# Moving edge-index and duplicate-count buffers into the first layer's scope, keeping edge scores in one buffer, and deepening the ring of gathered rows

A Trainium2 kernel in raw Bass, reviewed for correctness before it was run.

## The reference

~~~python
import numpy as np
import jax
import jax.numpy as jnp
def _softmax(x, axis=-1):
    return jax.nn.softmax(x, axis=axis)
def _gelu(x):
    return jax.nn.gelu(x, approximate=True)
def _silu(x):
    return jax.nn.silu(x)
def _sigmoid(x):
    return jax.nn.sigmoid(x)
def _layernorm(x, axis=-1, eps=1e-05):
    m = jnp.mean(x, axis=axis, keepdims=True)
    v = jnp.var(x, axis=axis, keepdims=True)
    return (x - m) / jnp.sqrt(v + eps)
def _scatter_add(tgt, idx, src, axis=0):
    return tgt.at[idx].add(src)
def _segment_sum(src, seg, n):
    return jax.ops.segment_sum(src, seg, n)
kernel_name = 'mk_gnn_resnorm_d2_gnn_r32_663407'
def setup_inputs(seed: int=0):
    np.random.seed(seed)
    _w = jnp.asarray
    def _rec_inputs():
        import jax
        import jax.numpy as jnp
        _gk = jax.random.key(seed)
        x = -0.0002928 + 1 * jax.random.normal(jax.random.fold_in(_gk, 1), (3125, 256), jnp.float32)
        src = jax.random.randint(jax.random.fold_in(_gk, 2), (50000,), 0, 3125, jnp.int32)
        dst = jnp.minimum((3125 * jax.random.uniform(jax.random.fold_in(_gk, 3), (50000,)) ** 2.0).astype(jnp.int32), 99999)
        _o = jnp.argsort(dst, stable=True)
        src = src[_o]
        dst = dst[_o]
        edge_attr_128 = -1.52775e-05 + 0.999936 * jax.random.normal(jax.random.fold_in(_gk, 12), (50000, 128), jnp.float32)
        edge_weight = jax.random.uniform(jax.random.fold_in(_gk, 14), (50000,), jnp.float32, 0.0, 0.999998)
        return (x, src, dst, edge_attr_128, edge_weight)
    x, src, dst, edge_attr_128, edge_weight = _rec_inputs()
    def _L0_gnn_setup():
        import jax, jax.numpy as jnp
        import numpy as np
        N_NODES = 512
        N_EDGES = 8192
        D_NODE = 256
        D_EDGE = 128
        OUT_DIM = 256
        N_LAYERS = 3
        def _auto_mlp_dims(inp_dim, out_dim, n_layers):
            dims = np.logspace(np.log(inp_dim), np.log(out_dim), n_layers + 1, base=np.e)
            return [int(d) for d in np.round(dims)[1:]]
        def _segment_mean(data, seg, num_segments):
            s = jax.ops.segment_sum(data, seg, num_segments=num_segments, indices_are_sorted=True)
            c = jax.ops.segment_sum(jnp.ones((data.shape[0], 1), data.dtype), seg, num_segments=num_segments, indices_are_sorted=True)
            return s / jnp.maximum(c, 1.0)
        key = jax.random.key(seed)
        ks = jax.random.split(key, 12)
        n_embed = jax.random.normal(ks[0], (N_NODES, D_NODE), dtype=jnp.float32)
        e_embed = jax.random.normal(ks[1], (N_EDGES, D_EDGE), dtype=jnp.float32)
        senders = jnp.sort(jax.random.randint(ks[2], (N_EDGES,), 0, N_NODES))
        receivers = jax.random.randint(ks[3], (N_EDGES,), 0, N_NODES)
        dims = _auto_mlp_dims(2 * D_NODE, OUT_DIM, N_LAYERS)
        in_dims = [2 * D_NODE] + dims[:-1]
        params = {}
        for i, (di, do) in enumerate(zip(in_dims, dims)):
            params[f'W{i}'] = jax.random.normal(ks[4 + i], (di, do), dtype=jnp.float32) / np.sqrt(di)
            params[f'b{i}'] = jnp.zeros((do,), dtype=jnp.float32)
        params['Wg'] = jax.random.normal(ks[10], (D_EDGE, dims[-1]), dtype=jnp.float32) / np.sqrt(D_EDGE)
        return dict(n_embed=n_embed, e_embed=e_embed, senders=senders, receivers=receivers, **params)
    _L0_gnn_all = _L0_gnn_setup()
    _L0_gnn_in = {k: v for k, v in _L0_gnn_all.items() if k in ('W0', 'b0', 'W1', 'b1', 'W2', 'b2', 'Wg')}
    del _L0_gnn_all
    def _L1_gnn_setup():
        import jax, jax.numpy as jnp
        import numpy as np
        N_NODES = 50000
        N_EDGES = 25000
        IN_F = 256
        OUT_F = 64
        HEADS = 4
        NEG_SLOPE = 0.2
        key = jax.random.key(seed)
        ks = jax.random.split(key, 6)
        x = jax.random.normal(ks[0], (N_NODES, IN_F), dtype=jnp.float32)
        edge_index = jax.random.randint(ks[1], (2, N_EDGES), 0, N_NODES, dtype=jnp.int32)
        edge_weight = jax.random.uniform(ks[2], (N_EDGES,), dtype=jnp.float32)
        gain = float(np.sqrt(2.0 / (1.0 + NEG_SLOPE ** 2)))
        w_bound = gain * np.sqrt(6.0 / (IN_F + OUT_F))
        a_bound = gain * np.sqrt(6.0 / (OUT_F + 1))
        W = jax.random.uniform(ks[3], (HEADS, IN_F, OUT_F), minval=-w_bound, maxval=w_bound, dtype=jnp.float32)
        a_src = jax.random.uniform(ks[4], (HEADS, OUT_F, 1), minval=-a_bound, maxval=a_bound, dtype=jnp.float32)
        a_dst = jax.random.uniform(ks[5], (HEADS, OUT_F, 1), minval=-a_bound, maxval=a_bound, dtype=jnp.float32)
        return {'x': x, 'edge_index': edge_index, 'edge_weight': edge_weight, 'W': W, 'a_src': a_src, 'a_dst': a_dst}
    _L1_gnn_all = _L1_gnn_setup()
    _L1_gnn_in = {k: v for k, v in _L1_gnn_all.items() if k in ('W', 'a_src', 'a_dst')}
    del _L1_gnn_all
    return {'x': x, 'src': src, 'dst': dst, 'edge_attr_128': edge_attr_128, 'edge_weight': edge_weight, 'L0_gnn_W0': _L0_gnn_in['W0'], 'L0_gnn_b0': _L0_gnn_in['b0'], 'L0_gnn_W1': _L0_gnn_in['W1'], 'L0_gnn_b1': _L0_gnn_in['b1'], 'L0_gnn_W2': _L0_gnn_in['W2'], 'L0_gnn_b2': _L0_gnn_in['b2'], 'L0_gnn_Wg': _L0_gnn_in['Wg'], 'L1_gnn_W': _L1_gnn_in['W'], 'L1_gnn_a_src': _L1_gnn_in['a_src'], 'L1_gnn_a_dst': _L1_gnn_in['a_dst']}
def reference(x, src, dst, edge_attr_128, edge_weight, L0_gnn_W0, L0_gnn_b0, L0_gnn_W1, L0_gnn_b1, L0_gnn_W2, L0_gnn_b2, L0_gnn_Wg, L1_gnn_W, L1_gnn_a_src, L1_gnn_a_dst):
    import jax
    import jax.numpy as jnp
    def _L0_gnn_ref(n_embed, e_embed, senders, receivers, W0, b0, W1, b1, W2, b2, Wg):
        import jax, jax.numpy as jnp
        import numpy as np
        N_NODES = 512
        N_EDGES = 8192
        D_NODE = 256
        D_EDGE = 128
        OUT_DIM = 256
        N_LAYERS = 3
        def _auto_mlp_dims(inp_dim, out_dim, n_layers):
            dims = np.logspace(np.log(inp_dim), np.log(out_dim), n_layers + 1, base=np.e)
            return [int(d) for d in np.round(dims)[1:]]
        def _segment_mean(data, seg, num_segments):
            s = jax.ops.segment_sum(data, seg, num_segments=num_segments, indices_are_sorted=True)
            c = jax.ops.segment_sum(jnp.ones((data.shape[0], 1), data.dtype), seg, num_segments=num_segments, indices_are_sorted=True)
            return s / jnp.maximum(c, 1.0)
        h = jnp.concatenate([n_embed[senders], n_embed[receivers]], axis=-1)
        h = jnp.tanh(h @ W0 + b0)
        h = jnp.tanh(h @ W1 + b1)
        h = h @ W2 + b2
        h = h * (e_embed @ Wg)
        return _segment_mean(h, senders, n_embed.shape[0])
    def _L1_gnn_ref(x, edge_index, edge_weight, W, a_src, a_dst):
        import jax, jax.numpy as jnp
        import numpy as np
        N_NODES = 50000
        N_EDGES = 25000
        IN_F = 256
        OUT_F = 64
        HEADS = 4
        NEG_SLOPE = 0.2
        num_nodes = x.shape[0]
        h = jnp.einsum('ni,hio->hno', x, W)
        attn_src = jnp.einsum('hno,hod->hn', h, a_src)
        attn_dst = jnp.einsum('hno,hod->hn', h, a_dst)
        src_idx, dst_idx = (edge_index[0], edge_index[1])
        e = attn_src[:, src_idx] + attn_dst[:, dst_idx]
        e = jnp.where(e >= 0, e, NEG_SLOPE * e)
        e = e * edge_weight[None, :]
        e_exp = jnp.exp(e - jnp.max(e))
        denom = jax.ops.segment_sum(e_exp.T, dst_idx, num_segments=num_nodes).T
        alpha = e_exp / (denom[:, dst_idx] + 1e-10)
        msg = h[:, src_idx] * alpha[..., None]
        out = jax.vmap(lambda m: jax.ops.segment_sum(m, dst_idx, num_segments=num_nodes))(msg)
        return jnp.transpose(out, (1, 0, 2)).reshape(num_nodes, HEADS * OUT_F)
    edge_index = jnp.stack([src, dst])
    x = _layernorm(x + _L0_gnn_ref(x, edge_attr_128, src, dst, L0_gnn_W0, L0_gnn_b0, L0_gnn_W1, L0_gnn_b1, L0_gnn_W2, L0_gnn_b2, L0_gnn_Wg), axis=-1)
    x = _layernorm(x + _L1_gnn_ref(x, edge_index, edge_weight, L1_gnn_W, L1_gnn_a_src, L1_gnn_a_dst), axis=-1)
    return x
_drawn_inputs = setup_inputs
def setup_inputs(seed=0):
    import zlib
    import numpy as np
    out = dict(_drawn_inputs(seed))
    spreads = {'L0_gnn_b0': (0.0, 0.446), 'L0_gnn_b1': (0.0, 0.297), 'L0_gnn_b2': (0.0, 0.1)}
    factors = {}
    for name, (base, spread) in spreads.items():
        noise = np.random.default_rng([zlib.crc32(name.encode()), seed]).standard_normal(out[name].shape)
        drawn = base * np.exp(spread * noise) if base else spread * noise
        out[name] = jnp.asarray(drawn.astype(out[name].dtype))
    for name, factor in factors.items():
        out[name] = (out[name] * factor).astype(out[name].dtype)
    return out
~~~

## The kernel before

This version passed the check below.

Parts that the change does not touch are left out, as marked.

~~~python
import numpy as np
import concourse.bass as bass
from concourse import mybir
from concourse.alu_op_type import AluOpType as ALU
from contextlib import ExitStack
P = 128
BLOCKS_PER_GROUP = 4
TABLES = 2
Y_RING = 8
SUM_LAG = 3
NEG_SLOPE = 0.2
LN_EPS = 1e-5
DENOM_EPS = 1e-10
LOWEST = -3.0e38
def build_program(nc, xT, x, src_cols, dst_cols, src_row, dst_row, eT, w_cols,
                  W0, b0, W1, b1, W2, b2, Wg, Wcat, WcatT, a_src, a_dst, out):
    f32, f32r, bf16, i32 = mybir.dt.float32, mybir.dt.float32r, mybir.dt.bfloat16, mybir.dt.int32
    ACT, AX = mybir.ActivationFunctionType, mybir.AxisListType
    D, N = xT.shape
    E = src_row.shape[0]
    H0, H1, OUT = W0.shape[1], W1.shape[1], W2.shape[1]
    HEADS, HD = a_src.shape[0], a_src.shape[1]
    DK = D // P
    NT = -(-N // P)
    NB = -(-E // P)
    NG = -(-NB // BLOCKS_PER_GROUP)
    GE = BLOCKS_PER_GROUP * P
    NPAIR = -(-NB // 2)
# ... lines 29 to 31 left out
    KS = S1[2] + R1
# ... lines 33 to 35 left out
    AW = OUT + 2
    BW = OUT + HEADS
    TR = (NT + 1) * P
    TC = 5
    NC = -(-NT // TC)
    TQ = NT * HEADS
    RQ = 125
    QC = E // RQ
    WB = P
# ... lines 45 to 58 left out
    def edges_of_group(g):
        return min(GE, E - g * GE)
    def k1(c):
        return P if c < F1 else R1
# ... lines 63 to 68 left out
    with ctx:
        def sb(name, shape, dt=f32, scope=ctx):
            return scope.enter_context(nc.sbuf_tensor(name, shape, dt))
        def sem(name):
            return ctx.enter_context(nc.semaphore(name))
        TA = nc.dram_tensor("TA", [N, H0], f32).ap()
        TB = nc.dram_tensor("TB", [N, H0], f32).ap()
        HT = nc.dram_tensor("HT", [N, BW], f32).ap()
        ST = nc.dram_tensor("ST", [N, HEADS], f32).ap()
        RD = nc.dram_tensor("RD", [2, E], bf16).ap()
        accA = [nc.dram_tensor(f"accA{k}", [TR, AW], f32).ap() for k in range(TABLES)]
        accB = nc.dram_tensor("accB", [TR, BW], f32).ap()
        ident = sb("ident", [P, P])
        lower = sb("lower", [P, P])
        iota_row = sb("iota_row", [P, P])
        p_i = sb("p_i", [P, 1], i32)
        p_f = sb("p_f", [P, 1])
        trash = sb("trash", [P, 1])
        src_c = sb("src_c", [P, NB], i32)
        dst_c = sb("dst_c", [P, NB], i32)
        src_f = sb("src_f", [P, NB])
        dst_f = sb("dst_f", [P, NB])
        tile_c = sb("tile_c", [P, NB, 2], bf16)
        tile_row = sb("tile_row", [P, NT], bf16)
        src_t = sb("src_t", [P, NB])
        dst_rel = sb("dst_rel", [P, NB])
        dst_g = sb("dst_g", [NG, GE], i32)
        low_g = sb("low_g", [NG, 2])
        low_all = sb("low_all", [P, NG])
        dup = sb("dup", [P, NB])
        to_a = sb("to_a", [P, NB], i32)
        to_b = sb("to_b", [P, NG], i32)
        to_f = sb("to_f", [P, BLOCKS_PER_GROUP])
        w_c = sb("w_c", [P, NB])
        xn = sb("xn", [P, NT, D])
        mv = sb("mv", [P, NT, 2])
        std = sb("std", [P, NT])
        rstd = sb("rstd", [P, NT])
        shift = sb("shift", [P, NT])
        eps = sb("eps", [P, 1])
        zeros = sb("zeros", [P, BW])
        ystage = sb("ystage", [P, Y_RING, BW])
        bcast_i = sb("bcast_i", [P, 2, GE], i32)
        sa = ExitStack()
        W1h = sb("W1h", [P, F1, H1], f32r, sa)
        W1l = sb("W1l", [P, F1, H1], f32r, sa)
        W1s = sb("W1s", [KS, H1], f32r, sa)
        W2h = sb("W2h", [K2, C2, OUT], f32r, sa)
        W2l = sb("W2l", [K2, C2, OUT], f32r, sa)
        Wgh = sb("Wgh", [P, OUT], f32r, sa)
        Wgl = sb("Wgl", [P, OUT], f32r, sa)
        b1c = sb("b1c", [K2, C2], f32, sa)
        GAR, GBR = 3, 2
        sn = ExitStack()
        xTf = sb("xTf", [P, DK, N], f32, sn)
        xTh = sb("xTh", [P, DK, N], f32r, sn)
        xTl = sb("xTl", [P, DK, N], f32r, sn)
# ... lines 126 to 131 left out
        stB = sb("stB", [P, N0R, H0], f32, sn)
        idx_rows = sb("idx_rows", [RQ, 2, QC], i32, sn)
        rem_i = sb("rem_i", [RQ, 2, QC], i32, sn)
        tile_i = sb("tile_i", [P, NB, 2], i32, sn)
        iota_i = sb("iota_i", [P, P], i32, sn)
        rem_b = sb("rem_b", [RQ, 2, QC], bf16, sn)
        W1f = sb("W1f", [P, C1, H1], f32, sn)
# ... lines 139 to 141 left out
        GA = sb("GA", [P, GAR * BLOCKS_PER_GROUP, H0], f32, sa)
        GB = sb("GB", [P, GBR * BLOCKS_PER_GROUP, H0], f32, sa)
        h1f = sb("h1f", [P, C1, GE], f32, sa)
        h1h = sb("h1h", [P, 2, F1, GE], f32r, sa)
        h1l = sb("h1l", [P, 2, F1, GE], f32r, sa)
        h1s = sb("h1s", [KS, 2, GE], f32r, sa)
        h2f = sb("h2f", [K2, C2, GE], f32, sa)
        h2h = sb("h2h", [K2, 2, C2, GE], f32r, sa)
        h2l = sb("h2l", [K2, 2, C2, GE], f32r, sa)
        ef = sb("ef", [P, 2, GE], f32, sa)
        eh = sb("eh", [P, 2, GE], f32r, sa)
        el = sb("el", [P, 2, GE], f32r, sa)
        gate = sb("gate", [P, 2, 2, OUT], f32, sa)
        mf = sb("mf", [P, 2, 2, OUT], f32, sa)
        mh = sb("mh", [P, 2, 2, AW], f32r, sa)
        ml = sb("ml", [P, 2, 2, AW], f32r, sa)
        EQR = 3 * BLOCKS_PER_GROUP
        eqA = sb("eqA", [P, EQR, P], f32r, sa)
        eq_low = sb("eq_low", [P, 2, P], bf16, sa)
        sa.close()
        sc, s1, s2, s3 = ExitStack(), ExitStack(), ExitStack(), ExitStack()
        cinv = sb("cinv", [P, NT, HEADS], f32, sc)
        cden = sb("cden", [P, NT, HEADS], f32, sc)
        stats = sb("stats", [P, NT, 6], f32, sc)
        node = sb("node", [P, 2, TQ], f32, sc)
        node_rest = sb("node_rest", [P, 2, TQ], f32, sc)
        node_p = sb("node_p", [P, 3, 2, TQ], bf16, sc)
        score = sb("score", [P, NB, HEADS], f32, sc)
        score2 = sb("score2", [P, NB, HEADS], f32, sc)
        top = sb("top", [P, 2], f32, sc)
        top_all = sb("top_all", [P, 2], f32, sc)
        neg_top = sb("neg_top", [P, 1], f32, sc)
        low_row = sb("low_row", [NG, P], f32, sc)
        outside = sb("outside", [1, 1], i32, sc)
        TSR = 2
        tab = sb("tab", [P, TSR, TABLES, TC, BW], f32, s1)
        XTR = 4
        x1T = sb("x1T", [P, XTR, DK, P], f32, s1)
        Wc = sb("Wc", [P, DK, OUT + 2 * HEADS], f32, s1)
        WcT = sb("WcT", [P, DK, OUT], f32, s1)
        ablk = sb("ablk", [P, DK, 2 * HEADS], f32, s1)
        hst = sb("hst", [P, 4, BW], f32, s1)
        s1.close()
        HGR = 26
        Hg = sb("Hg", [P, HGR * BLOCKS_PER_GROUP, BW], f32, sc)
        SCORED = 22
        scored = sb("scored", [P, SCORED * BLOCKS_PER_GROUP, HEADS], f32, sc)
        LEAD = 4
        REMG = 2
        rem = sb("rem", [P, 2, 2, REMG * GE], bf16, s2)
        HOTR = 4
        hot = sb("hot", [P, HOTR, 2, GE], bf16, s2)
        own = sb("own", [P, 2, BLOCKS_PER_GROUP * 2 * NT], bf16, s2)
        picked = sb("picked", [P, 2, BLOCKS_PER_GROUP * 2 * TQ], f32, s2)
        s2.close()
        XBR = 3
        xb = sb("xb", [P, XBR, BLOCKS_PER_GROUP, BW], f32, s3)
        in_window = sb("in_window", [P, XBR, BLOCKS_PER_GROUP, P], f32, s3)
        eq_lowb = sb("eq_lowb", [P, P], f32, s3)
        to_u = sb("to_u", [P, 1], i32, s3)
        s3.close()
        sc.close()
        bank = [ctx.enter_context(nc.psum_tensor(f"bank{i}", [P, 512], f32)) for i in range(8)]
        PT, PL1, PG, P2, PY = bank[0:2], bank[2:4], bank[4], bank[5], bank[6:8]
        s_const = sem("s_const")
        s_dc = sem("s_dc")
        s_ldw = sem("s_ldw")
        s_ldx = [sem(f"s_ldx{i}") for i in range(4)]
        s_ldi = sem("s_ldi")
        s_rd = sem("s_rd")
        s_zero = sem("s_zero")
        s_w0 = sem("s_w0")
# ... lines 214 to 305 left out
        PARTS = 4
# ... lines 307 to 351 left out
        def _(dve):
# ... lines 353 to 373 left out
            for i in range(PARTS):
                dve.wait_ge(s_xh, i + 1)
                lo(xTl[:, :, part_cols(i)], xTf[:, :, part_cols(i)], xTh[:, :, part_cols(i)]).then_inc(s_xl, 1)
            dve.wait_ge(s_ldi, 16 * (5 + (E % GE > 0)))
            const(dve.tensor_copy(src_f[:, :], src_c[:, :]))
            const(dve.tensor_copy(dst_f[:, :], dst_c[:, :]))
# ... lines 380 to 434 left out
            def multiply(q):
# ... lines 436 to 440 left out
                dve.tensor_tensor(mf[0:n, q % 2, 0:k, :].rearrange("p i d -> p (i d)"), P2[0:n, 0:k * OUT],
                                  gate[0:n, q % 2, 0:k, :].rearrange("p i d -> p (i d)"), ALU.mult).then_inc(s_mul, 1)
            def gated_lo(q):
                k, n = len(blocks_of_pair(q)), rows_of_block(2 * q)
                dve.wait_ge(s_mh, q + 1)
                lo(ml[0:n, q % 2, 0:k, 0:OUT], mf[0:n, q % 2, 0:k, :], mh[0:n, q % 2, 0:k, 0:OUT]).then_inc(s_ml, 1)
            def equality(g, i):
                dve.wait_ge(s_bc[g % 2], 16 * (g // 2 + 1))
                for b in blocks_of_group(g)[2 * i:2 * i + 2]:
# ... lines 450 to 455 left out
                    if b >= 2:
                        dve.wait_ge(s_dup, b - 1)
                    dve.scalar_tensor_tensor(eq_low[0:n, b % 2, 0:n], same, src_f[0:n, b:b + 1], lower[0:n, 0:n],
                                             ALU.is_equal, ALU.mult, accum_out=dup[0:n, b:b + 1]).then_inc(s_dup, 1)
            def table_rows(g):
                dve.wait_ge(s_dup, blocks_of_group(g)[-1] + 1)
                runs = same_rows(blocks_of_group(g))
                if g >= 1:
# ... lines 464 to 520 left out
            def mean(rows, tiles, k, u):
# ... lines 522 to 529 left out
                for j, t in enumerate(tiles):
                    n = rows_of_tile(t)
                    dve.scalar_tensor_tensor(xn[0:n, t, :], rows[0:n, 0, j, 0:OUT], cinv[0:n, t, 0:1],
                                             xn[0:n, t, :], ALU.mult, ALU.add).then_inc(s_res, 1)
            def attention(rows, tiles, k, u):
                t0 = tiles[0]
# ... lines 536 to 541 left out
                dve.tensor_tensor(heads, heads, cinv[:, t0:t0 + k, :].unsqueeze(3).to_broadcast([P, k, HEADS, HD]),
                                  ALU.mult).then_inc(s_att, 1)
                dve.wait_ge(s_att, u - NC + 1)
                for j, t in enumerate(tiles):
# ... lines 546 to 556 left out
            if rest:
                const(dve.tensor_reduce(low_g[0:NG, 0:1], dst_g[0:NG, 0:rest], AX.X, ALU.min))
                const(dve.tensor_reduce(low_g[0:whole, 1:2], dst_g[0:whole, rest:GE], AX.X, ALU.min))
                const(dve.tensor_tensor(low_g[0:whole, 0:1], low_g[0:whole, 0:1], low_g[0:whole, 1:2], ALU.min))
            else:
                const(dve.tensor_reduce(low_g[:, 0:1], dst_g[:, :], AX.X, ALU.min))
            wait_stage_a(dve)
            dve.tensor_scalar(low_row[:, :], iota_row[0:NG, :], 0.0, low_g[:, 0:1], ALU.mult, ALU.add).then_inc(s_low, 1)
            const(dve.memset(ablk[:, :, :], 0.0), "ablk")
            const(dve.memset(node[:, :, :], 0.0), "node clear")
# ... lines 567 to 579 left out
                if g1 > g0:
                    v = slice(b0_, b0_ + (g1 - g0) * k)
                    const(dve.tensor_tensor(dst_rel[:, v].rearrange("p (g k) -> p g k", k=k),
                                            dst_f[:, v].rearrange("p (g k) -> p g k", k=k),
                                            low_all[:, g0:g1].unsqueeze(2).to_broadcast([P, g1 - g0, k]),
                                            ALU.subtract))
            dve.wait_ge(s_hc, NT)
            const(dve.tensor_copy(node_p[:, 0], node[:, :, :]))
            const(dve.tensor_tensor(node_rest[:, :, :], node[:, :, :], node_p[:, 0], ALU.subtract))
            const(dve.tensor_copy(node_p[:, 1], node_rest[:, :, :]))
            const(dve.tensor_tensor(node_p[:, 2], node_rest[:, :, :], node_p[:, 1], ALU.subtract), "node")
            const(dve.tensor_reduce(top[:, 1:2], dst_rel[:, :], AX.X, ALU.max))
            def one_hot(i):
                g, sides = b1_group(i), b1_sides(i)
                n, load = edges_of_group(g), i // REMG
                if i % REMG == 0:
                    dve.wait_ge(s_rem[load % 2], 16 * (load // 2 + 1))
                if i >= HOTR:
                    dve.wait_ge(s_O, i - HOTR + 1)
                a, v = (g % REMG) * GE, slice(sides[0], 2)
                dve.tensor_scalar(hot[:, i % HOTR, v, 0:n], rem[:, load % 2, v, a:a + n], p_f[:, :], None,
                                  ALU.is_equal).then_inc(s_hot, 1)
            def own_tile(i):
                m = len(b1_sides(i))
                if i >= 2:
                    dve.wait_ge(s_pick, i - 1)
                for run in same_rows(blocks_of_group(b1_group(i))):
                    n, b, k = rows_of_block(run[0]), run[0], len(run)
                    j = b % BLOCKS_PER_GROUP
                    last = dve.tensor_tensor(
                        own[0:n, i % 2, m * NT * j:m * NT * (j + k)].rearrange("p (b s t) -> p b s t", s=m, t=NT),
                        tile_row[0:n, :].unsqueeze(1).unsqueeze(1).to_broadcast([n, k, m, NT]),
                        tile_c[0:n, b:b + k, 2 - m:2].unsqueeze(3).to_broadcast([n, k, m, NT]), ALU.is_equal)
                last.then_inc(s_own, 1)
            def pick(i):
# ... lines 615 to 619 left out
                for k_bank, blocks in b1_banks(i):
                    for run in same_rows(blocks):
                        n, j, k = rows_of_block(run[0]), run[0] % BLOCKS_PER_GROUP, len(run)
                        a, u = (run[0] - blocks[0]) * m * TQ, k * m
                        last = dve.tensor_tensor(
                            picked[0:n, i % 2, m * TQ * j:m * TQ * (j + k)].rearrange("p (u t h) -> p u t h", t=NT, h=HEADS),
                            bank[k_bank][0:n, a:a + u * TQ].rearrange("p (u t h) -> p u t h", t=NT, h=HEADS),
                            own[0:n, i % 2, m * NT * j:m * NT * (j + k)].rearrange("p (u t) -> p u t", t=NT)
                            .unsqueeze(3).to_broadcast([n, u, NT, HEADS]), ALU.mult)
                last.then_inc(s_pick, 1)
            def edge_scores(i):
                m = len(b1_sides(i))
                dve.wait_ge(s_pick, i + 1)
                for run in same_rows(blocks_of_group(b1_group(i))):
                    n, b, k = rows_of_block(run[0]), run[0], len(run)
                    j = b % BLOCKS_PER_GROUP
                    last = dve.tensor_reduce(
                        score[0:n, b:b + k, :],
                        picked[0:n, i % 2, m * TQ * j:m * TQ * (j + k)].rearrange("p (b u h) -> p b h u", b=k, h=HEADS),
                        AX.X, ALU.add)
                last.then_inc(s_sc, 1)
# ... lines 641 to 649 left out
            dve.wait_ge(s_sc, NG)
            for g in range(HGR):
                dve.wait_ge(s_hg[g], group_arrivals(HGR, g))
            nb, sb_ = HGR * BLOCKS_PER_GROUP, SCORED * BLOCKS_PER_GROUP
            dve.tensor_tensor(score[:, 0:nb, :], score[:, 0:nb, :], Hg[:, :, OUT:BW], ALU.add).then_inc(s_sc, 1)
            dve.wait_ge(s_sg, 16 * sb_)
            dve.tensor_tensor(score[:, nb:nb + sb_, :], score[:, nb:nb + sb_, :], scored[:, :, :], ALU.add)\
                .then_inc(s_sc, 1)
            b2 = [0]
            def step(ins, name=None):
                b2[0] += 1
                ins.then_inc(s_b2, 1)
                dve.wait_ge(s_b2, b2[0])
                B2[name] = b2[0]
            dve.wait_ge(s_sc, NG + 2)
            runs = same_rows(range(NB))
            for run in runs:
                n, b, k = rows_of_block(run[0]), run[0], len(run)
                v = score[0:n, b:b + k, :]
                step(dve.scalar_tensor_tensor(score2[0:n, b:b + k, :], v, NEG_SLOPE, v, ALU.mult, ALU.max))
            if rows_of_block(NB - 1) < P:
                step(dve.memset(score[:, NB - 1, :], LOWEST))
            for run in runs:
                n, b, k = rows_of_block(run[0]), run[0], len(run)
                step(dve.tensor_tensor(score[0:n, b:b + k, :], score2[0:n, b:b + k, :],
                                       w_c[0:n, b:b + k].unsqueeze(2).to_broadcast([n, k, HEADS]), ALU.mult))
            step(dve.tensor_reduce(top[:, 0:1], score[:, :, :].rearrange("p b h -> p (b h)"), AX.X, ALU.max), "top")
            dve.wait_ge(s_top, 1)
            step(dve.tensor_scalar(neg_top[:, :], top_all[:, 0:1], -1.0, None, ALU.mult), "neg")
            step(dve.tensor_scalar(outside[:, :], top_all[0:1, 1:2], float(WB), None, ALU.is_ge), "outside")
            def weigh(o, rows, weights, n, k):
                return dve.tensor_tensor(o.rearrange("p k (h d) -> p k h d", d=HD),
                                         rows.rearrange("p k (h d) -> p k h d", d=HD),
                                         weights.unsqueeze(3).to_broadcast([n, k, HEADS, HD]), ALU.mult)
            dve.wait_ge(s_ex, 1)
            for g in range(NG):
                if g >= XBR:
                    dve.wait_ge(s_YB, g - XBR + 1)
                runs = same_rows(blocks_of_group(g))
                for run in runs:
                    n, b, k = rows_of_block(run[0]), run[0], len(run)
                    j = b % BLOCKS_PER_GROUP
                    last = dve.tensor_tensor(in_window[0:n, g % XBR, j:j + k, :],
                                             iota_row[0:n, :].unsqueeze(1).to_broadcast([n, k, WB]),
                                             dst_rel[0:n, b:b + k].unsqueeze(2).to_broadcast([n, k, WB]), ALU.is_equal)
                last.then_inc(s_win, 1)
                dve.wait_ge(s_hg[g % HGR], group_arrivals(HGR, g))
                for run in runs:
                    n, b, k = rows_of_block(run[0]), run[0], len(run)
                    j, r = b % BLOCKS_PER_GROUP, b % (HGR * BLOCKS_PER_GROUP)
                    last = weigh(xb[0:n, g % XBR, j:j + k, 0:OUT], Hg[0:n, r:r + k, 0:OUT], score2[0:n, b:b + k, :], n, k)
                last.then_inc(s_xb, 1)
            with if_outside(dve):
                dve.wait_ge(s_YB, NG)
                for run in same_rows(range(NB)):
                    n, b, k = rows_of_block(run[0]), run[0], len(run)
                    last = dve.scalar_tensor_tensor(
                        score[0:n, b:b + k, :], dst_rel[0:n, b:b + k].unsqueeze(2).to_broadcast([n, k, HEADS]),
                        float(WB), score2[0:n, b:b + k, :], ALU.is_ge, ALU.mult)
                last.then_inc(s_ukeep, 1)
                dve.wait_ge(s_ukeep, 1)
                dve.wait_ge(s_dup, NB)
                for b in range(NB):
                    n = rows_of_block(b)
                    dve.wait_ge(s_ubc, 16 * (b + 1))
                    if b >= 1:
                        dve.wait_ge(s_up, b)
                        dve.wait_ge(s_us, 16 * b)
                    same = bcast_i[0:n, 0, 0:n]
                    dve.tensor_scalar(in_window[0:n, 0, 0, 0:n], same, dst_f[0:n, b:b + 1], None, ALU.is_equal)\
                        .then_inc(s_ueq, 1)
                    dve.scalar_tensor_tensor(eq_lowb[0:n, 0:n], same, dst_f[0:n, b:b + 1], lower[0:n, 0:n],
                                             ALU.is_equal, ALU.mult, accum_out=dup[0:n, b:b + 1]).then_inc(s_udup, 1)
                    dve.wait_ge(s_udup, b + 1)
                    dve.tensor_scalar(to_f[0:n, 0:1], dst_f[0:n, b:b + 1], trash[0:n, :], None, ALU.subtract)\
                        .then_inc(s_utof, 1)
                    dve.wait_ge(s_utof, 2 * b + 1)
                    dve.scalar_tensor_tensor(to_f[0:n, 1:2], dup[0:n, b:b + 1], 0.0, to_f[0:n, 0:1],
                                             ALU.is_equal, ALU.mult).then_inc(s_utof, 1)
                    dve.wait_ge(s_utof, 2 * b + 2)
                    dve.tensor_scalar(to_u[0:n, :], to_f[0:n, 1:2], trash[0:n, :], None, ALU.add).then_inc(s_uto, 1)
                    dve.wait_ge(s_uto, b + 1)
                    dve.wait_ge(s_ug, 16 * (b + 1))
                    dve.tensor_copy(xb[0:n, 0, 0, OUT:BW], score[0:n, b, :])
                    weigh(xb[0:n, 0, 0:1, 0:OUT], Hg[0:n, 0:1, 0:OUT], score[0:n, b:b + 1, :], n, 1).then_inc(s_ux, 1)
            for c in range(NC):
                residual(c, NC + c, BW, attention)
                if c >= 1:
                    norm_factors(c - 1, NC + c - 1)
            norm_factors(NC - 1, 2 * NC - 1)
        @block.sync
        def _(sp):
            sp.dma_start(W0f[:, :, :], W0.rearrange("(k p) n -> p k n", p=P)).then_inc(s_w0, 16)
            for i in range(PARTS):
                sp.dma_start(xTf[:, :, part_cols(i)],
                             xT[:, part_cols(i)].rearrange("(k p) n -> p k n", p=P)).then_inc(s_ldx[i], 16)
            sp.dma_start(b0b[:, :], b0.partition_broadcast(P)).then_inc(s_b0, 16)
            sp.dma_start(src_c[:, :], src_cols).then_inc(s_ldi, 16)
            sp.dma_start(dst_c[:, :], dst_cols).then_inc(s_ldi, 16)
            full = (E // GE) * GE
            sp.dma_start(dst_g[0:E // GE, :], dst_row[0:full].rearrange("(g e) -> g e", e=GE)).then_inc(s_ldi, 16)
            if full < E:
                sp.dma_start(dst_g[E // GE:NG, 0:E - full], dst_row[full:E].rearrange("(g e) -> g e", g=1))\
                  .then_inc(s_ldi, 16)
            sp.dma_start(idx_rows[:, 0, :], src_row.rearrange("(p j) -> p j", p=RQ)).then_inc(s_ldi, 16)
            sp.dma_start(idx_rows[:, 1, :], dst_row.rearrange("(p j) -> p j", p=RQ)).then_inc(s_ldi, 16)
            for c in range(C1):
                sp.dma_start(W1f[0:k1(c), c, :], W1[c * P:c * P + k1(c), :]).then_inc(s_ldw, 16)
# ... lines 758 to 779 left out
            for g in range(NG):
                n = edges_of_group(g)
                if g >= 2:
                    sp.wait_ge(s_eh, g - 1)
                    sp.wait_ge(s_el, g - 1)
                sp.dma_start(ef[:, g % 2, 0:n], eT[:, g * GE:g * GE + n]).then_inc(s_e[g % 2], 16)
                if g >= 2:
                    sp.wait_ge(s_dup, g * BLOCKS_PER_GROUP - BLOCKS_PER_GROUP)
                sp.dma_start(bcast_i[:, g % 2, 0:n],
                             src_row[g * GE:g * GE + n].partition_broadcast(P)).then_inc(s_bc[g % 2], 16)
                for table, width in {2: [(t, AW) for t in accA], 8: [(accB, BW)]}.get(g, []):
                    clear(table, width, 0)
# ... lines 792 to 802 left out
            sp.wait_ge(s_dc, DC["ablk"])
            for h in range(HEADS):
                k, r = divmod(h * HD, P)
                sp.dma_start(ablk[r:r + HD, k, h:h + 1], a_src[h, :, :]).then_inc(s_ldc, 16)
                sp.dma_start(ablk[r:r + HD, k, HEADS + h:HEADS + h + 1], a_dst[h, :, :]).then_inc(s_ldc, 16)
            load_tables(sp, accA, AW, 0, range(TSR, NC))
            for t in range(NT):
# ... lines 810 to 814 left out
            sp.dma_start(ST[0:full * P, :].rearrange("(t p) h -> p t h", p=P),
                         node[:, 0, 0:full * HEADS].rearrange("p (t h) -> p t h", h=HEADS)).then_inc(s_st, 16)
            sp.dma_start(ST[full * P:N, :], node[0:N - full * P, 0, full * HEADS:TQ]).then_inc(s_st, 16)
            for i in range(NG // REMG):
                g = b1_group(i * REMG)
                a, n = g * GE, min(REMG * GE, E - g * GE)
                if i == 0:
                    sp.wait_ge(s_rd, 16)
                if i >= 2:
                    sp.wait_ge(s_hot, (i - 1) * REMG)
                sp.dma_start(rem[:, i % 2, :, 0:n], RD[:, a:a + n].partition_broadcast(P)).then_inc(s_rem[i % 2], 16)
            with if_outside(sp):
                for b in range(NB):
                    n = rows_of_block(b)
                    if b >= 1:
                        sp.wait_ge(s_udup, b)
                    sp.dma_start(bcast_i[:, 0, 0:n], dst_row[b * P:b * P + n].partition_broadcast(P)).then_inc(s_ubc, 16)
                sp.wait_ge(s_us, 16 * NB)
            sp.wait_ge(s_scB, 16 * NG)
            load_tables(sp, [accB], BW, NC, range(NC))
            for t in range(NT):
                n = rows_of_tile(t)
                sp.wait_ge(s_x1, NT + t + 1)
                sp.dma_start(out[t * P:t * P + n, :], xn[0:n, t, :]).then_inc(s_out, 16)
            sp.wait_ge(s_out, 16 * NT)
        @block.gpsimd
        def _(pool):
            pool.iota(iota_i[:, :], pattern=[[1, P]], base=0, channel_multiplier=0).then_inc(s_const, 1)
            pool.iota(p_i[:, :], pattern=[[0, 1]], base=0, channel_multiplier=1).then_inc(s_const, 1)
# ... lines 844 to 904 left out
            pool.wait_ge(s_b2, B2["top"])
            pool.partition_all_reduce(top_all[:, :], top[:, :], P, bass.bass_isa.ReduceOp.max).then_inc(s_top, 1)
            pool.wait_ge(s_lows, 2)
            pool.wait_ge(s_zero, 32 * (TABLES + 1))
            scattered = 0
            for g in range(min(HGR, NG), NG):
                pool.wait_ge(s_xb, g - HGR + 1)
                for j, b in enumerate(blocks_of_group(g)):
                    gather_h_rows(b, b % (HGR * BLOCKS_PER_GROUP), s_hg[g % HGR])
# ... lines 914 to 933 left out
        def _(pe):
# ... lines 935 to 1039 left out
            pe.wait_ge(s_Yc, NB)
            pe.wait_ge(s_ldc, 16 * (2 + 2 * HEADS))
            for i in range(DK):
                for k in range(DK):
# ... lines 1044 to 1102 left out
            with if_outside(pe):
                pe.wait_ge(s_YBc, NG)
                for b in range(NB):
# ... lines 1106 to 1110 left out
                    pe.matmul(bank[0][0:n, 0:BW], in_window[0:n, 0, 0, 0:n], xb[0:n, 0, 0, :],
                              start=True, stop=True).then_inc(s_up, 1)
        def rows_copy(act, copy, t):
            n = rows_of_tile(t)
            act.wait_ge(s_H, t + 1)
            if t >= 4:
                act.wait_ge(s_ht[t % 4], 16 * (t // 4))
            copy(node[0:n, :, t * HEADS:(t + 1) * HEADS],
                 bank[t % 4][0:n, OUT:OUT + 2 * HEADS].rearrange("p (s h) -> p s h", h=HEADS))
            copy(hst[0:n, t % 4, :], bank[t % 4][0:n, 0:BW]).then_inc(s_hc, 1)
        @block.scalar
        def _(act):
            def copy(o, i):
                return act.activation(o, i, ACT.Copy)
            act.wait_ge(s_w0, 16)
            copy(W0h[:, :, :], W0f[:, :, :]).then_inc(s_wh, 1)
            for i in range(PARTS):
                act.wait_ge(s_ldx[i], 16)
                copy(xTh[:, :, part_cols(i)], xTf[:, :, part_cols(i)]).then_inc(s_xh, 1)
            act.wait_ge(s_ldw, 16 * (C1 + 2 * C2 + 2))
            copy(W1h[:, :, :], W1f[:, 0:F1, :])
# ... lines 1132 to 1138 left out
            last.then_inc(s_wh, 1)
            copy(Wgh[:, :], Wgf[:, :]).then_inc(s_wh, 1)
            for t in range(NT):
                n = rows_of_tile(t)
                act.wait_ge(s_n0, 2 * t + 2)
                if t >= N0R:
                    act.wait_ge(s_tb[t % N0R], 16 * (t // N0R))
                copy(stB[0:n, t % N0R, :], bank[(2 * t + 1) % 8][0:n, 0:H0]).then_inc(s_n0b, 1)
            def tanh1(g, c):
                u, n = C1 * g + c, edges_of_group(g)
# ... lines 1149 to 1168 left out
            def tanh2(g, m):
# ... lines 1170 to 1173 left out
                act.activation(h2f[0:k2(m), m, 0:n], PL1[u % 2][0:k2(m), 0:n], ACT.Tanh,
                               bias=b1c[0:k2(m), m:m + 1]).then_inc(s_tanh2, 1)
                act.wait_ge(s_tanh2, u + 1)
                if g >= 2:
                    act.wait_ge(s_L2, 2 * (g - 1))
                copy(h2h[0:k2(m), g % 2, m, 0:n], h2f[0:k2(m), m, 0:n]).then_inc(s_h2h, 1)
            def edge_hi(g):
                n = edges_of_group(g)
                act.wait_ge(s_e[g % 2], 16 * (g // 2 + 1))
                if g >= 2:
                    act.wait_ge(s_G, 2 * (g - 1))
                copy(eh[:, g % 2, 0:n], ef[:, g % 2, 0:n]).then_inc(s_eh, 1)
            def gate_copy(q):
                act.wait_ge(s_G, q + 1)
                if q >= 2:
                    act.wait_ge(s_mul, q - 1)
                k, n = len(blocks_of_pair(q)), rows_of_block(2 * q)
                copy(gate[0:n, q % 2, 0:k, :].rearrange("p i d -> p (i d)"), PG[0:n, 0:k * OUT]).then_inc(s_gate, 1)
            def gated_hi(q):
                act.wait_ge(s_mul, q + 1)
                if q >= 2:
                    act.wait_ge(s_Y, 2 * (q - 1))
                k, n = len(blocks_of_pair(q)), rows_of_block(2 * q)
                copy(mh[0:n, q % 2, 0:k, 0:OUT], mf[0:n, q % 2, 0:k, :]).then_inc(s_mh, 1)
            def sums_copy(b, banks, width, done, landed, tables, copied):
                n = rows_of_block(b)
                act.wait_ge(done, b + 1)
                if b >= Y_RING:
                    act.wait_ge(landed[b % tables], 16 * ((b - Y_RING) // tables + 1))
                copy(ystage[0:n, b % Y_RING, 0:width], banks[b % len(banks)][0:n, 0:width]).then_inc(copied, 1)
            wait_stage_n0(act)
            act.wait_ge(s_dc, DC["ones"])
# ... lines 1206 to 1230 left out
            act.wait_ge(s_wa, 1)
            copy(Wc[:, :, OUT:OUT + 2 * HEADS],
                 bank[0][:, 0:DK * 8].rearrange("p (i c) -> p i c", c=8)).then_inc(s_wac, 1)
            act.wait_ge(s_dc, DC["node clear"])
            def deviations(c, u):
                tiles = tiles_of_chunk(c)
                v = slice(tiles[0], tiles[-1] + 1)
                act.wait_ge(s_mv, NT * (u // NC) + tiles[-1] + 1)
                act.activation(std[:, v], mv[:, v, 1], ACT.Sqrt, bias=eps[:, :]).then_inc(s_std, 1)
            def normalise(c, u):
                act.wait_ge(s_shift, u + 1)
                for t in tiles_of_chunk(c):
                    n = rows_of_tile(t)
                    act.activation(xn[0:n, t, :], xn[0:n, t, :], ACT.Identity, bias=shift[0:n, t:t + 1],
                                   scale=rstd[0:n, t:t + 1]).then_inc(s_x1, 1)
            deviations(0, 0)
            for t in range(NT):
# ... lines 1248 to 1250 left out
                    normalise(t // TC, t // TC)
                n = rows_of_tile(t)
                act.wait_ge(s_x1t, t + 1)
                if t >= XTR:
                    act.wait_ge(s_H, t - XTR + 1)
                copy(x1T[:, t % XTR, :, 0:n],
                     bank[4 + t % 4][:, 0:DK * P].rearrange("p (k r) -> p k r", r=P)[:, :, 0:n]).then_inc(s_x1c, 1)
                if t >= 2:
                    rows_copy(act, copy, t - 2)
            rows_copy(act, copy, NT - 2)
            rows_copy(act, copy, NT - 1)
            act.wait_ge(s_b2, B2["neg"])
            act.activation(score2[:, :, :], score[:, :, :], ACT.Exp, bias=neg_top[:, :]).then_inc(s_ex, 1)
            act.wait_ge(s_ex, 1)
            for g in range(NG + 2):
                if g < NG:
                    if g >= XBR:
                        act.wait_ge(s_YB, g - XBR + 1)
                    for run in same_rows(blocks_of_group(g)):
                        n, j, k = rows_of_block(run[0]), run[0] - g * BLOCKS_PER_GROUP, len(run)
                        last = copy(xb[0:n, g % XBR, j:j + k, OUT:BW], score2[0:n, run[0]:run[0] + k, :])
                    last.then_inc(s_xe, 1)
                if g >= 2:
                    w = g - 2
                    act.wait_ge(s_YB, w + 1)
                    if w == 0:
                        for k in range(TABLES):
                            act.wait_ge(s_scA[k], ring_total(TABLES, k, NB))
                    if w >= Y_RING:
                        act.wait_ge(s_scB, 16 * (w - Y_RING + 1))
                    copy(ystage[:, w % Y_RING, :], bank[w % 8][:, 0:BW]).then_inc(s_YBc, 1)
            with if_outside(act):
                act.wait_ge(s_scB, 16 * NG)
                for b in range(NB):
                    n = rows_of_block(b)
                    act.wait_ge(s_up, b + 1)
                    if b >= 1:
                        act.wait_ge(s_us, 16 * b)
                    copy(ystage[0:n, 0, :], bank[0][0:n, 0:BW]).then_inc(s_uy, 1)
            for c in range(NC):
                deviations(c, NC + c)
# ... lines 1292 to 1294 left out
_INS = ["xT", "x", "src_cols", "dst_cols", "src_row", "dst_row", "eT", "w_cols", "W0", "b0", "W1", "b1",
        "W2", "b2", "Wg", "Wcat", "WcatT", "a_src", "a_dst"]
def kernel(x, src, dst, edge_attr_128, edge_weight, L0_gnn_W0, L0_gnn_b0, L0_gnn_W1, L0_gnn_b1, L0_gnn_W2,
# ... lines 1298 to 1305 left out
    W = np.asarray(L1_gnn_W)
# ... lines 1307 to 1314 left out
    for name in _INS:
        a = np.ascontiguousarray(laid[name])
        arrays[f"in_{name}"] = a
        args.append(nc.dram_tensor(f"in_{name}", a.shape, mybir.dt.from_np(a.dtype), kind="ExternalInput").ap())
    args.append(nc.dram_tensor("out_0", np.asarray(x).shape, mybir.dt.float32, kind="ExternalOutput").ap())
# ... lines 1320 to 1323 left out
~~~

## The change

The change frees SBUF in the attention stage so that more gathered rows of `HT` can stay resident. Five buffers used only by the first layer (`src_f`, `src_t`, `dup`, `to_a`, `bcast_i`) move into the scope `sa`, and `score2` goes away because leaky ReLU, edge weighting and Exp now run in place in `score`. The freed space raises `HGR` from 26 to 30, and `SCORED` drops from 22 to 18 so that the same 48 groups take their source score from gathers. The fallback path for edges outside the window gets its own small buffers, `dup_u` and `dst_u`.

~~~diff
--- before.py
+++ after.py
@@ -85,19 +85,15 @@
         p_f = sb("p_f", [P, 1])
         trash = sb("trash", [P, 1])
         src_c = sb("src_c", [P, NB], i32)
         dst_c = sb("dst_c", [P, NB], i32)
-        src_f = sb("src_f", [P, NB])
         dst_f = sb("dst_f", [P, NB])
         tile_c = sb("tile_c", [P, NB, 2], bf16)
         tile_row = sb("tile_row", [P, NT], bf16)
-        src_t = sb("src_t", [P, NB])
         dst_rel = sb("dst_rel", [P, NB])
         dst_g = sb("dst_g", [NG, GE], i32)
         low_g = sb("low_g", [NG, 2])
         low_all = sb("low_all", [P, NG])
-        dup = sb("dup", [P, NB])
-        to_a = sb("to_a", [P, NB], i32)
         to_b = sb("to_b", [P, NG], i32)
         to_f = sb("to_f", [P, BLOCKS_PER_GROUP])
         w_c = sb("w_c", [P, NB])
         xn = sb("xn", [P, NT, D])
@@ -107,10 +103,14 @@
         shift = sb("shift", [P, NT])
         eps = sb("eps", [P, 1])
         zeros = sb("zeros", [P, BW])
         ystage = sb("ystage", [P, Y_RING, BW])
-        bcast_i = sb("bcast_i", [P, 2, GE], i32)
         sa = ExitStack()
+        src_f = sb("src_f", [P, NB], f32, sa)
+        src_t = sb("src_t", [P, NB], f32, sa)
+        dup = sb("dup", [P, NB], f32, sa)
+        to_a = sb("to_a", [P, NB], i32, sa)
+        bcast_i = sb("bcast_i", [P, 2, GE], i32, sa)
         W1h = sb("W1h", [P, F1, H1], f32r, sa)
         W1l = sb("W1l", [P, F1, H1], f32r, sa)
         W1s = sb("W1s", [KS, H1], f32r, sa)
         W2h = sb("W2h", [K2, C2, OUT], f32r, sa)
@@ -166,9 +166,8 @@
         node = sb("node", [P, 2, TQ], f32, sc)
         node_rest = sb("node_rest", [P, 2, TQ], f32, sc)
         node_p = sb("node_p", [P, 3, 2, TQ], bf16, sc)
         score = sb("score", [P, NB, HEADS], f32, sc)
-        score2 = sb("score2", [P, NB, HEADS], f32, sc)
         top = sb("top", [P, 2], f32, sc)
         top_all = sb("top_all", [P, 2], f32, sc)
         neg_top = sb("neg_top", [P, 1], f32, sc)
         low_row = sb("low_row", [NG, P], f32, sc)
@@ -181,11 +180,11 @@
         WcT = sb("WcT", [P, DK, OUT], f32, s1)
         ablk = sb("ablk", [P, DK, 2 * HEADS], f32, s1)
         hst = sb("hst", [P, 4, BW], f32, s1)
         s1.close()
-        HGR = 26
+        HGR = 30
         Hg = sb("Hg", [P, HGR * BLOCKS_PER_GROUP, BW], f32, sc)
-        SCORED = 22
+        SCORED = 18
         scored = sb("scored", [P, SCORED * BLOCKS_PER_GROUP, HEADS], f32, sc)
         LEAD = 4
         REMG = 2
         rem = sb("rem", [P, 2, 2, REMG * GE], bf16, s2)
@@ -197,8 +196,10 @@
         XBR = 3
         xb = sb("xb", [P, XBR, BLOCKS_PER_GROUP, BW], f32, s3)
         in_window = sb("in_window", [P, XBR, BLOCKS_PER_GROUP, P], f32, s3)
         eq_lowb = sb("eq_lowb", [P, P], f32, s3)
+        dup_u = sb("dup_u", [P, 1], f32, s3)
+        dst_u = sb("dst_u", [P, P], i32, s3)
         to_u = sb("to_u", [P, 1], i32, s3)
         s3.close()
         sc.close()
         bank = [ctx.enter_context(nc.psum_tensor(f"bank{i}", [P, 512], f32)) for i in range(8)]
@@ -588,8 +589,10 @@
             const(dve.tensor_tensor(node_rest[:, :, :], node[:, :, :], node_p[:, 0], ALU.subtract))
             const(dve.tensor_copy(node_p[:, 1], node_rest[:, :, :]))
             const(dve.tensor_tensor(node_p[:, 2], node_rest[:, :, :], node_p[:, 1], ALU.subtract), "node")
             const(dve.tensor_reduce(top[:, 1:2], dst_rel[:, :], AX.X, ALU.max))
+            if rows_of_block(NB - 1) < P:
+                const(dve.memset(score[:, NB - 1, :], LOWEST))
             def one_hot(i):
                 g, sides = b1_group(i), b1_sides(i)
                 n, load = edges_of_group(g), i // REMG
                 if i % REMG == 0:
@@ -665,14 +668,12 @@
             runs = same_rows(range(NB))
             for run in runs:
                 n, b, k = rows_of_block(run[0]), run[0], len(run)
                 v = score[0:n, b:b + k, :]
-                step(dve.scalar_tensor_tensor(score2[0:n, b:b + k, :], v, NEG_SLOPE, v, ALU.mult, ALU.max))
-            if rows_of_block(NB - 1) < P:
-                step(dve.memset(score[:, NB - 1, :], LOWEST))
+                step(dve.scalar_tensor_tensor(score[0:n, b:b + k, :], v, NEG_SLOPE, v, ALU.mult, ALU.max))
             for run in runs:
                 n, b, k = rows_of_block(run[0]), run[0], len(run)
-                step(dve.tensor_tensor(score[0:n, b:b + k, :], score2[0:n, b:b + k, :],
+                step(dve.tensor_tensor(score[0:n, b:b + k, :], score[0:n, b:b + k, :],
                                        w_c[0:n, b:b + k].unsqueeze(2).to_broadcast([n, k, HEADS]), ALU.mult))
             step(dve.tensor_reduce(top[:, 0:1], score[:, :, :].rearrange("p b h -> p (b h)"), AX.X, ALU.max), "top")
             dve.wait_ge(s_top, 1)
             step(dve.tensor_scalar(neg_top[:, :], top_all[:, 0:1], -1.0, None, ALU.mult), "neg")
@@ -696,36 +697,35 @@
                 dve.wait_ge(s_hg[g % HGR], group_arrivals(HGR, g))
                 for run in runs:
                     n, b, k = rows_of_block(run[0]), run[0], len(run)
                     j, r = b % BLOCKS_PER_GROUP, b % (HGR * BLOCKS_PER_GROUP)
-                    last = weigh(xb[0:n, g % XBR, j:j + k, 0:OUT], Hg[0:n, r:r + k, 0:OUT], score2[0:n, b:b + k, :], n, k)
+                    last = weigh(xb[0:n, g % XBR, j:j + k, 0:OUT], Hg[0:n, r:r + k, 0:OUT], score[0:n, b:b + k, :], n, k)
                 last.then_inc(s_xb, 1)
             with if_outside(dve):
                 dve.wait_ge(s_YB, NG)
                 for run in same_rows(range(NB)):
                     n, b, k = rows_of_block(run[0]), run[0], len(run)
                     last = dve.scalar_tensor_tensor(
                         score[0:n, b:b + k, :], dst_rel[0:n, b:b + k].unsqueeze(2).to_broadcast([n, k, HEADS]),
-                        float(WB), score2[0:n, b:b + k, :], ALU.is_ge, ALU.mult)
+                        float(WB), score[0:n, b:b + k, :], ALU.is_ge, ALU.mult)
                 last.then_inc(s_ukeep, 1)
                 dve.wait_ge(s_ukeep, 1)
-                dve.wait_ge(s_dup, NB)
                 for b in range(NB):
                     n = rows_of_block(b)
                     dve.wait_ge(s_ubc, 16 * (b + 1))
                     if b >= 1:
                         dve.wait_ge(s_up, b)
                         dve.wait_ge(s_us, 16 * b)
-                    same = bcast_i[0:n, 0, 0:n]
+                    same = dst_u[0:n, 0:n]
                     dve.tensor_scalar(in_window[0:n, 0, 0, 0:n], same, dst_f[0:n, b:b + 1], None, ALU.is_equal)\
                         .then_inc(s_ueq, 1)
                     dve.scalar_tensor_tensor(eq_lowb[0:n, 0:n], same, dst_f[0:n, b:b + 1], lower[0:n, 0:n],
-                                             ALU.is_equal, ALU.mult, accum_out=dup[0:n, b:b + 1]).then_inc(s_udup, 1)
+                                             ALU.is_equal, ALU.mult, accum_out=dup_u[0:n, :]).then_inc(s_udup, 1)
                     dve.wait_ge(s_udup, b + 1)
                     dve.tensor_scalar(to_f[0:n, 0:1], dst_f[0:n, b:b + 1], trash[0:n, :], None, ALU.subtract)\
                         .then_inc(s_utof, 1)
                     dve.wait_ge(s_utof, 2 * b + 1)
-                    dve.scalar_tensor_tensor(to_f[0:n, 1:2], dup[0:n, b:b + 1], 0.0, to_f[0:n, 0:1],
+                    dve.scalar_tensor_tensor(to_f[0:n, 1:2], dup_u[0:n, :], 0.0, to_f[0:n, 0:1],
                                              ALU.is_equal, ALU.mult).then_inc(s_utof, 1)
                     dve.wait_ge(s_utof, 2 * b + 2)
                     dve.tensor_scalar(to_u[0:n, :], to_f[0:n, 1:2], trash[0:n, :], None, ALU.add).then_inc(s_uto, 1)
                     dve.wait_ge(s_uto, b + 1)
@@ -827,9 +827,9 @@
                 for b in range(NB):
                     n = rows_of_block(b)
                     if b >= 1:
                         sp.wait_ge(s_udup, b)
-                    sp.dma_start(bcast_i[:, 0, 0:n], dst_row[b * P:b * P + n].partition_broadcast(P)).then_inc(s_ubc, 16)
+                    sp.dma_start(dst_u[:, 0:n], dst_row[b * P:b * P + n].partition_broadcast(P)).then_inc(s_ubc, 16)
                 sp.wait_ge(s_us, 16 * NB)
             sp.wait_ge(s_scB, 16 * NG)
             load_tables(sp, [accB], BW, NC, range(NC))
             for t in range(NT):
@@ -1259,17 +1259,17 @@
                     rows_copy(act, copy, t - 2)
             rows_copy(act, copy, NT - 2)
             rows_copy(act, copy, NT - 1)
             act.wait_ge(s_b2, B2["neg"])
-            act.activation(score2[:, :, :], score[:, :, :], ACT.Exp, bias=neg_top[:, :]).then_inc(s_ex, 1)
+            act.activation(score[:, :, :], score[:, :, :], ACT.Exp, bias=neg_top[:, :]).then_inc(s_ex, 1)
             act.wait_ge(s_ex, 1)
             for g in range(NG + 2):
                 if g < NG:
                     if g >= XBR:
                         act.wait_ge(s_YB, g - XBR + 1)
                     for run in same_rows(blocks_of_group(g)):
                         n, j, k = rows_of_block(run[0]), run[0] - g * BLOCKS_PER_GROUP, len(run)
-                        last = copy(xb[0:n, g % XBR, j:j + k, OUT:BW], score2[0:n, run[0]:run[0] + k, :])
+                        last = copy(xb[0:n, g % XBR, j:j + k, OUT:BW], score[0:n, run[0]:run[0] + k, :])
                     last.then_inc(s_xe, 1)
                 if g >= 2:
                     w = g - 2
                     act.wait_ge(s_YB, w + 1)
~~~

## The check

The check is the build for the chip, then a run in the instruction-level simulator with its race detector on. The run must end, and the outputs must be finite and agree with the reference within bounds. The ways it can end:

A. it passes
B. a data race: two accesses to the same memory (SBUF, PSUM or DRAM) that nothing orders, a PSUM bank conflict among them
C. a semaphore race: a wait that different increments can meet, or an increment or clear that is not ordered with a wait and can change what the wait sees
D. deadlock or hang: instructions wait on each other for ever, whether the build finds the cycle, the simulator stops, or the run times out
E. NaN or inf turns up in an output or on the way
F. wrong values: finite, but they differ from the reference by more than the check allows
G. a read of memory that was never written or still holds another tile's data, or an access out of bounds
H. the build refuses the kernel: no space, an operand or instruction that the hardware rules do not allow, or a check of the builder such as low-precision accumulation
I. the chip stops the program with an error

## The review, before the run

Sizes: N=3125 and E=50000 give NT=25, NB=391 (last block 80 rows), NG=98, BW=260 and TQ=100.

**Reuse of the five moved buffers (most risk).** `sc` now starts where `src_f` starts. Per partition, relative to that point, approximately:
- `src_f` is 0–1564, `src_t` to 3128, `dup` to 4692, `to_a` to 6256, `bcast_i` to 10352, then `W1h`.
- `cinv`, `cden`, `stats` and `node` fill 0–2200, `node_rest` and `node_p` run to 4200, and `score` covers 4200–10456.

The earliest overwrite is `memset(node...)`, over `src_f` and `src_t`. In the lines shown only DVE touches those two. It comes after `wait_stage_a(dve)`, and `table_rows` has already waited on `s_dup`.

`node_rest` and `node_p` cover `src_t` and `dup`. They are written after `dve.wait_ge(s_hc, NT)`, much later.

`to_a` is the one buffer with an asynchronous reader, the scatter into `accA`. Only `score` covers it, and `score` is first written after the layer's means. Those means need tables loaded from a fully scattered `accA`, so `s_scA` and the table load order the two.

`bcast_i` arrives under `s_bc`, is read by DVE, and is also covered only by `score`.

**Other overlays.** The `s1` buffers slide about 16.6 KB lower relative to stage A. `low_row` now covers `W1h`, `tab` covers the weights and the start of `GA`, and `Wc`, `WcT` and `ablk` cover `GA`. The old `node` and `low_row` already covered stage-A weights, so `wait_stage_a` must already mean that PE has finished the layer. Its body is not shown.

**The early LOWEST memset.** `const(dve.memset(score[:, NB - 1, :], LOWEST))` covers 128 rows, and `edge_scores` then writes rows 0–79. `const` must wait for its own instruction, since the `node_p`/`node_rest` chain depends on that, so the two writes are ordered. The added gather scores reach blocks 0–191 only. Leaky ReLU and the weights act on `[0:n]`. Rows 80–127 therefore still hold LOWEST at the max and at Exp, as before, and no unwritten byte is read. The new `const` follows the one named "node", so that recorded count is unchanged.

**In-place score.** Each `step` waits for the previous one, and input and output patterns are identical. ACT overwrites `score` after `B2["neg"]`, which follows the max. DVE and ACT read the exponentials after `s_ex`. The fallback's in-place mask waits for `s_YB` at NG, so every `xb` copy and product is finished.

**Ring counts.** HGR+SCORED stays 48, and both 30 and 18 are even, so two-group `rem` loads stay aligned. Blocks split as 120+72=192, against 104+88 before. `s_sg` expects 16·72. The index `b % 120` never splits a group. Reuse of slot g waits `s_xb >= g - 30 + 1`, and `group_arrivals(HGR, g)` takes the depth as an argument. Gathers start only after `HT` is complete, so the `s1` buffers under `Hg` are dead.

**Space.** `Hg` grows by 16640 B. Savings are 10352 (moved), 6256 (`score2`) and 256 (`scored`), 16864 in all. The `s2` peak is about 209.8 KB, 224 B below the old one. The `s3` peak, with 516 B added, is about 205.9 KB. The stage-A peak is unchanged, since the moved bytes merely change scope. The Trainium skill's SBUF page puts the usable figure near 208 KiB (212,992 B). Four more `s_hg` semaphores bring a rough count to about 145 of the 256 on the core, of which some are reserved.

**Fallback path.** `dst_u` lies over `picked`. SP writes it only inside `if_outside`, whose flag comes after all of B1. Later trips wait on `s_udup`, which signals the second of DVE's two reads. At the sparse end there are about 8 edges per node, so 512 edges span about 64 nodes, below the window of 128. The branch should not be taken.

**Numerics.** The operations and their order are the same.

**Least trust:** the hidden body of `wait_stage_a` and any unshown late reader of `to_a` or `src_t`.

Chances: A 86%, B 6%, C 0.5%, D 1%, E 0.5%, F 1.5%, G 1.5%, H 2.5%, I 0.5%.

Forecast: A.

## The result

The version passed the check.

## An earlier try

An earlier version of this change gave wrong values:

~~~text
output 0 (3125, 256): relative error 5.344e-02 (under 2e-2 is asked for); farthest at (3122, 120): 0.6203420162200928 for -2.662222146987915
~~~

From that version to this one:

~~~diff
--- before.py
+++ after.py
@@ -584,18 +584,20 @@
                                             dst_f[:, v].rearrange("p (g k) -> p g k", k=k),
                                             low_all[:, g0:g1].unsqueeze(2).to_broadcast([P, g1 - g0, k]),
                                             ALU.subtract))
             dve.wait_ge(s_hc, NT)
             const(dve.tensor_copy(node_p[:, 0], node[:, :, :]))
             const(dve.tensor_tensor(node_rest[:, :, :], node[:, :, :], node_p[:, 0], ALU.subtract))
             const(dve.tensor_copy(node_p[:, 1], node_rest[:, :, :]))
             const(dve.tensor_tensor(node_p[:, 2], node_rest[:, :, :], node_p[:, 1], ALU.subtract), "node")
             const(dve.tensor_reduce(top[:, 1:2], dst_rel[:, :], AX.X, ALU.max))
+            if rows_of_block(NB - 1) < P:
+                const(dve.memset(score[:, NB - 1, :], LOWEST))
             def one_hot(i):
                 g, sides = b1_group(i), b1_sides(i)
                 n, load = edges_of_group(g), i // REMG
                 if i % REMG == 0:
                     dve.wait_ge(s_rem[load % 2], 16 * (load // 2 + 1))
                 if i >= HOTR:
                     dve.wait_ge(s_O, i - HOTR + 1)
                 a, v = (g % REMG) * GE, slice(sides[0], 2)
                 dve.tensor_scalar(hot[:, i % HOTR, v, 0:n], rem[:, load % 2, v, a:a + n], p_f[:, :], None,
@@ -662,20 +664,18 @@
                 ins.then_inc(s_b2, 1)
                 dve.wait_ge(s_b2, b2[0])
                 B2[name] = b2[0]
             dve.wait_ge(s_sc, NG + 2)
             runs = same_rows(range(NB))
             for run in runs:
                 n, b, k = rows_of_block(run[0]), run[0], len(run)
                 v = score[0:n, b:b + k, :]
                 step(dve.scalar_tensor_tensor(score[0:n, b:b + k, :], v, NEG_SLOPE, v, ALU.mult, ALU.max))
-            if rows_of_block(NB - 1) < P:
-                step(dve.memset(score[:, NB - 1, :], LOWEST))
             for run in runs:
                 n, b, k = rows_of_block(run[0]), run[0], len(run)
                 step(dve.tensor_tensor(score[0:n, b:b + k, :], score[0:n, b:b + k, :],
                                        w_c[0:n, b:b + k].unsqueeze(2).to_broadcast([n, k, HEADS]), ALU.mult))
             step(dve.tensor_reduce(top[:, 0:1], score[:, :, :].rearrange("p b h -> p (b h)"), AX.X, ALU.max), "top")
             dve.wait_ge(s_top, 1)
             step(dve.tensor_scalar(neg_top[:, :], top_all[:, 0:1], -1.0, None, ALU.mult), "neg")
             step(dve.tensor_scalar(outside[:, :], top_all[0:1, 1:2], float(WB), None, ALU.is_ge), "outside")
             def weigh(o, rows, weights, n, k):
~~~

## Which parts matter

Each of these was run through the same check:

- the change without its part at lines 718 to 727 (from `same = bcast_i[0:n, 0, 0:n]`) of the kernel before: passed the check

## Why

**The padding memset in the shared `score` buffer.** With NB = 391, the last block (390) holds 50000 − 390·128 = 80 edges, so rows 80 to 127 need a neutral value.

In the kernel before, leaky ReLU wrote `score2`. The memset then filled all 128 rows of `score[:, NB - 1, :]`, and the weighting product rewrote rows 0 to 79 from `score2`. The memset was harmless only because the live values sat in another buffer.

The earlier try removed `score2` but left the memset between the two steps. Leaky ReLU wrote `score[0:80, 390]`, and the memset then replaced all four heads with LOWEST. The product scaled that by `w_c`, and Exp turned it into zero, so 80 real edges vanished from both the sums and the denominators.

`dst` is sorted, with about 8 edges per node at the sparse end, so 80 edges are about the last 10 nodes. The tool's farthest point, (3122, 120), lies there. If its relative error is a ratio of norms, 10 rows in 3125, each wrong by about its own size, give about sqrt(0.0032) = 0.057, near the reported 5.344e-02. Everything stayed finite and ordered, so only the comparison could catch it.

This version puts `const(dve.memset(score[:, NB - 1, :], LOWEST))` ahead of the score loop. `edge_scores` later overwrites `[0:n]`, and the ReLU and the product also touch only `[0:n]`. Rows 80 to 127 keep LOWEST up to the max. Moving this memset is the only edit between the failing and passing versions, so the runs decide this point.

**In-place arithmetic.** Each stage reads and writes `score` with the same pattern, and `step` waits on `s_b2` after each instruction. ACT runs Exp after `act.wait_ge(s_b2, B2["neg"])`, which follows the max. DVE reads the result after `dve.wait_ge(s_ex, 1)`, and ACT reads it after `act.wait_ge(s_ex, 1)`. Dropping either `s_ex` wait could let raw scores be used in place of the exponentials (not run).

**Moved buffers.** Counted from the start of `sa`, the five buffers take 10352 bytes per partition. In `sc`, `node` lies at about 1400 to 2200 and `score` at about 4200 to 10500. The memset of `node` follows `wait_stage_a(dve)`, and `score` is first written after `dve.wait_ge(s_hc, NT)`. The early memset itself lands in the last 16 bytes of `score`, over `W1h`, whose last use belongs to the first layer. The race detector ran over all of this and the version passed. The body of `wait_stage_a` is left out, so its exact waits are not confirmed here.

**Ring depth.** HGR + SCORED is still 48, and both new values are even, which fits REMG = 2. The split is 120 + 72 blocks. `s_sg` is awaited at `16 * sb_`, and slot reuse waits on `g - HGR + 1`, so all visible counts follow the constants.

**Fallback path.** The version that kept the old fallback lines 718 to 727 also passed. There `same` reads `bcast_i`, whose bytes by then belong to `score`, while SP loads `dst_u`. Had the branch run, the fallback would have read bytes that hold another buffer's data. The pass therefore points to the branch not being taken on these inputs. By reading, `dst_u` and `dup_u` are ordered by `s_ubc`, `s_udup` and `s_utof`, but the runs appear not to have exercised them.

**Not settled:** the bodies of `const`, `wait_stage_a` and the gather helpers, and whether the fallback is correct when taken.

## On a chip

The fallback under `if_outside` appears not to have run, so inputs in which an edge's `dst` lies 128 or more above its group's lowest would execute untested code on a chip; this rests on the code and on the run that kept the old lines. The Trainium skill's VectorE page measured stale reads between dependent Vector instructions with no semaphore between them, and the visible chain of `step` instructions waits on `s_b2` after each one; no chip run is shown.

## The review in hindsight

The forecast was right. The deciding step was the paragraph on the early memset: "`edge_scores` then writes rows 0–79", with rows 80 to 127 left at LOWEST through the max and Exp. The earlier try shows that this was the sensitive place, and the review traced it with the right row and block numbers. Its estimate that the fallback branch "should not be taken" agrees with the run that kept the old fallback lines and passed.

There are two small points. The line "The operations and their order are the same" holds for the arithmetic on live values but leaves out the memset, whose move from after leaky ReLU to before the score loop is what keeps the values right; the review treats that move in its own paragraph. Among the other letters B got 6% and F 1.5%; the race weight fits the bodies that were not shown, while the earlier try shows that a nearby slip gives silent wrong values. The review does not say why the memset was safe in its old place, namely that the live copy was in `score2`.

## What to carry to other kernels

When two buffers are merged into one, list every write to either of them, fills and padding included, and ask which of them was harmless only because the live data sat in the other buffer. For a memset over all partitions of a partly filled block, check that no live value sits in the rows it covers at that point, and that it is ordered with the writes that follow. Such a slip can be fully ordered and finite, as here, and then neither a race detector nor a NaN check sees it. A pass also says little about a conditional branch that the inputs may not take: here a version whose fallback read a buffer whose bytes had passed to `score` passed too.
